# A change to a kernel

A Trainium2 kernel in Tile. Each change is traced through the code before it is run; then its result is given, and at the end why.

## The inputs

From the reference program:

~~~python
kernel_name = 'mk_prb_d1_jaxref_r8_fd708a'
_drawn_inputs = setup_inputs
def setup_inputs(seed: int=0):
    np.random.seed(seed)
    _w = jnp.asarray
    def _L0_attn_setup():
        import jax, jax.numpy as jnp
        import numpy as np
        N_HEADS = 16
        LOCAL_WINDOW = 64
        ROPE_BASE = 10000.0
        def _rotate_half(x):
            x1 = x[..., 0::2]
            x2 = x[..., 1::2]
            return jnp.stack((-x2, x1), axis=-1).reshape(x.shape)
        def _rope_cache(T, hd, dtype):
            half = hd // 2
            inv_freq = 1.0 / ROPE_BASE ** (jnp.arange(half, dtype=dtype) / half)
            t = jnp.arange(T, dtype=dtype)
            freqs = t[:, None] * inv_freq[None, :]
            cos = jnp.repeat(jnp.cos(freqs), 2, axis=-1)
            sin = jnp.repeat(jnp.sin(freqs), 2, axis=-1)
            return (cos, sin)
        key = jax.random.key(seed)
        k1, k2, k3, k4 = jax.random.split(key, 4)
        B, T, C = (2, 256, 128)
        x = jax.random.normal(k1, (B, T, C), dtype=jnp.float32)
        Wqkv = jax.random.normal(k2, (3 * C, C), dtype=jnp.float32) * 0.02
        Wproj = jax.random.normal(k3, (C, C), dtype=jnp.float32) * 0.02
        bproj = jax.random.normal(k4, (C,), dtype=jnp.float32) * 0.02
        return {'x': x, 'Wqkv': Wqkv, 'Wproj': Wproj, 'bproj': bproj}
    _L0_attn_in = _L0_attn_setup()
    def _L0_ffn_setup():
        import jax, jax.numpy as jnp
        import numpy as np
        NUM_EXPERTS = 8
        TOP_K = 2
        D = 128
        H = 4 * D
        B, S = (4, 256)
        key = jax.random.key(seed)
        ks = jax.random.split(key, 8)
        s = 0.02
        return {'x': jax.random.normal(ks[0], (B, S, D), dtype=jnp.float32), 'gate_w': jax.random.normal(ks[1], (NUM_EXPERTS, D), dtype=jnp.float32) * s, 'gate_b': jnp.zeros((NUM_EXPERTS,), dtype=jnp.float32), 'w1': jax.random.normal(ks[2], (NUM_EXPERTS, D, H), dtype=jnp.float32) * s, 'b1': jnp.zeros((NUM_EXPERTS, H), dtype=jnp.float32), 'w2': jax.random.normal(ks[3], (NUM_EXPERTS, H, D), dtype=jnp.float32) * s, 'b2': jnp.zeros((NUM_EXPERTS, D), dtype=jnp.float32)}
    _L0_ffn_in = _L0_ffn_setup()
    _d = {'L0_attn_x': _L0_attn_in['x'], 'L0_attn_Wqkv': _L0_attn_in['Wqkv'], 'L0_attn_Wproj': _L0_attn_in['Wproj'], 'L0_attn_bproj': _L0_attn_in['bproj'], 'L0_ffn_gate_w': _L0_ffn_in['gate_w'], 'L0_ffn_gate_b': _L0_ffn_in['gate_b'], 'L0_ffn_w1': _L0_ffn_in['w1'], 'L0_ffn_b1': _L0_ffn_in['b1'], 'L0_ffn_w2': _L0_ffn_in['w2'], 'L0_ffn_b2': _L0_ffn_in['b2']}
    _x0 = _d['L0_attn_x']
    _d['L0_attn_x'] = jax.random.normal(jax.random.fold_in(jax.random.key(seed), 1), (32, 256, 128), dtype=_x0.dtype)
    del _x0
    return _d
def setup_inputs(seed=0):
    import zlib
    import numpy as np
    out = dict(_drawn_inputs(seed))
    spreads = {'L0_ffn_gate_b': (0.0, 0.1), 'L0_ffn_b1': (0.0, 0.48), 'L0_ffn_b2': (0.0, 0.1)}
    factors = {'L0_attn_Wqkv': 6.39, 'L0_attn_Wproj': 6.27, 'L0_attn_bproj': 2.773}
    for name, (base, spread) in spreads.items():
        noise = np.random.default_rng([zlib.crc32(name.encode()), seed]).standard_normal(out[name].shape)
        drawn = base * np.exp(spread * noise) if base else spread * noise
        out[name] = jnp.asarray(drawn.astype(out[name].dtype))
    for name, factor in factors.items():
        out[name] = (out[name] * factor).astype(out[name].dtype)
    return out
~~~

## The kernel

This version passes the check below. Parts that the changes do not touch are left out, as marked.

~~~python
import math
from contextlib import ExitStack
import numpy as np
import concourse.bass as bass
import concourse.tile as tile
from concourse import mybir
from concourse.masks import make_identity
from concourse._compat import with_exitstack
F32 = mybir.dt.float32
I32 = mybir.dt.int32
BF16 = mybir.dt.bfloat16
AF = mybir.ActivationFunctionType
ALU = mybir.AluOpType
AX = mybir.AxisListType
PSUM = bass.MemoryType.PSUM
P = 128
NH = 16
HD = 8
WIN = 64
T = 256
NE = 8
# ... lines 22 to 24 left out
TB = 512
NT = TB // P
BT = 256
NB = 71
HB = 64
NR = HB + 12
# ... lines 31 to 39 left out
C_ALL = C_BLK + NB
def constants():
# ... lines 42 to 44 left out
    e = np.arange(NE)
    c[:, C_PRE : C_PRE + P] = p[:, None] < p[None, :]
    c[:, C_TIE : C_TIE + NE] = NE - e
    c[:, C_NUM : C_NUM + NE] = e
    c[:, C_BLK : C_BLK + NB] = np.arange(NB)
# ... lines 50 to 59 left out
        at = C_PICK + HB * i
        c[:HB, at : at + HB] = np.eye(HB, dtype=f)
        c[HB + 3 * i : HB + 3 * i + 3, at : at + HB] = 1
    half = HD // 2
    inv = f(1.0) / f(ROPE_BASE) ** (np.arange(half, dtype=f) / f(half))
    freq = np.arange(T, dtype=f)[None, :] * inv[p % 32 // 8][:, None]
    c[:, C_COS : C_COS + T] = np.cos(freq)
    c[:, C_SIN : C_SIN + T] = np.sin(freq)
    return c, np.zeros((P, 2 * P), f)
@with_exitstack
def tile_layer(
    ctx: ExitStack,
    tc: tile.TileContext,
    x: bass.AP,
    wqkv: bass.AP,
    wproj: bass.AP,
    bproj: bass.AP,
    gate_w: bass.AP,
    gate_b: bass.AP,
    w1: bass.AP,
    b1: bass.AP,
    w2: bass.AP,
    b2: bass.AP,
    cst: bass.AP,
    zero: bass.AP,
    out: bass.AP,
):
    nc = tc.nc
    B, _, D = x.shape
    H = w1.shape[2]
    NHC = H // P
    NU = B * T // TB
    NN = NU * NT
    xf = x.rearrange("b t d -> (b t) d")
    of = out.rearrange("b t d -> (b t) d")
    keep = ctx.enter_context(tc.tile_pool(name="keep", bufs=1))
    def kept(name, shape, dtype=F32):
        return keep.tile(shape, dtype, tag=name, name=name)
    ident = kept("ident", [P, P])
    make_identity(nc, ident)
    raw = ExitStack()
    rawp = raw.enter_context(tc.tile_pool(name="raw", bufs=1))
    wqkv_n = rawp.tile([P, 3, D], F32, tag="wqkv_n", name="wqkv_n")
    nc.sync.dma_start(out=wqkv_n, in_=wqkv.rearrange("(t p) c -> p t c", p=P))
    c = kept("c", [P, C_ALL])
    nc.scalar.dma_start(out=c, in_=cst)
    gw_n = rawp.tile([NE, D], F32, tag="gw_n", name="gw_n")
    nc.scalar.dma_start(out=gw_n, in_=gate_w)
    gb = kept("gb", [P, NE])
    nc.scalar.dma_start(out=gb, in_=gate_b.partition_broadcast(P))
    xs = []
    for u in range(NU):
        xu = kept(f"x{u}", [P, NT, D])
        nc.sync.dma_start(
            out=xu, in_=xf[u * TB : (u + 1) * TB, :].rearrange("(n p) d -> p n d", p=P)
        )
        xs.append(xu)
    wproj_n = rawp.tile([P, D], F32, tag="wproj_n", name="wproj_n")
    nc.scalar.dma_start(out=wproj_n, in_=wproj)
    b1_n = rawp.tile([NE * NHC, P], F32, tag="b1_n", name="b1_n")
    nc.scalar.dma_start(out=b1_n, in_=b1.rearrange("e (c p) -> (e c) p", p=P))
    bproj_b = kept("bproj_b", [P, D])
    nc.scalar.dma_start(out=bproj_b, in_=bproj.partition_broadcast(P))
    xs_d = tc.dram_tile([NB * BT, D], F32, name="xs_d")
# ... lines 124 to 132 stand in the diff
    wT = kept("wT", [P, 3, D])
    wrT = kept("wrT", [P, 2, D])
# ... lines 135 to 141 stand in the diff
    slot = kept("slot", [P, NN, 2], I32)
    exps = kept("exps", [1, NB], I32)
    b1_b = kept("b1_b", [P, NB, NHC])
    xnT = [kept(f"xnT{u}", [P, TB]) for u in range(NU)]
    with tc.tile_pool(name="ps_0", bufs=2, space=PSUM) as ps_0, raw:
        def setup(name):
            return ps_0.tile([P, 512], F32, tag="setup", name=name)
        pw = setup("pw")
        for t in range(3):
            nc.tensor.transpose(pw[:, t * D : (t + 1) * D], wqkv_n[:, t, :], ident)
        nc.vector.tensor_copy(wT[:, 2, :], pw[:, 2 * D : 3 * D])
        for t in range(2):
            natural = pw[:, t * D : (t + 1) * D].rearrange(
                "p (i s d) -> p i d s", i=4, s=4
            )
            pairs = wT[:, t, :].rearrange("p (i m two s) -> p i m two s", i=4, m=4, two=2)
            rpairs = wrT[:, t, :].rearrange("p (i m two s) -> p i m two s", i=4, m=4, two=2)
            nc.vector.tensor_copy(
                wT[:, t, :].rearrange("p (i d s) -> p i d s", i=4, d=HD), natural
# ... lines 161 to 164 left out
        nc.tensor.matmul(pw2[:, 0:NE], lhsT=gw_n, rhs=ident[0:NE, 0:NE], start=True, stop=True)
        nc.vector.tensor_copy(gwT, pw2[:, 0:NE])
        pw3 = setup("pw3")
        nc.tensor.transpose(pw3[:, 0:D], wproj_n, ident)
        nc.vector.tensor_copy(wpT, pw3[:, 0:D])
        pw4 = setup("pw4")
        n1 = NE * NHC
        nc.tensor.matmul(pw4[:, 0:n1], lhsT=b1_n, rhs=ident[0:n1, 0:n1], start=True, stop=True)
        nc.vector.tensor_copy(b1T, pw4[:, 0:n1])
    mq = kept("mq", [P, 2, 2 * HB], BF16)
    nc.vector.tensor_copy(
        mq, c[:, C_MQ : C_MQ + 4 * HB].rearrange("p (n k) -> p n k", n=2)
    )
    unit = kept("unit", [P, P], BF16)
    nc.vector.tensor_copy(unit, ident)
    unit2 = kept("unit2", [P, HB], BF16)
    nc.vector.tensor_copy(unit2[0:HB, :], ident[0:HB, 0:HB])
    nc.vector.tensor_copy(unit2[HB:P, :], ident[HB:P, HB:P])
    pick_i = kept("pick_i", [NR, 4, HB], BF16)
    nc.vector.tensor_copy(
# ... lines 185 to 229 stand in the diff
        def wide(a):
            return a.unsqueeze(2).to_broadcast([P, NN, NE])
        def col(at, n=NE):
            return c[:, at : at + n].unsqueeze(1).to_broadcast([P, NN, n])
        def highest(w, name):
            m = temp(f"m{name}", [P, NN])
            nc.vector.tensor_reduce(m, w, AX.X, ALU.max)
            oh = temp(f"oh{name}", [P, NN, NE])
            nc.vector.tensor_tensor(oh, w, wide(m), ALU.is_equal)
            yield
            nc.vector.tensor_mul(oh, oh, col(C_TIE))
            t = temp("t", [P, NN])
            nc.vector.tensor_reduce(t, oh, AX.X, ALU.max)
            yield
            nc.vector.tensor_tensor(oh, oh, wide(t), ALU.is_equal)
            return m, oh
        m0, oh0 = yield from highest(w_all, "0")
        rest = temp("rest", [P, NN, NE])
        nc.vector.scalar_tensor_tensor(rest, oh0, NEG, w_all, ALU.mult, ALU.add)
        m1, oh1 = yield from highest(rest, "1")
        ex = temp("ex", [P, NN])
        nc.vector.tensor_sub(ex, m1, m0)
        nc.scalar.activation(ex, ex, AF.Exp)
        den = temp("den", [P, NN])
        nc.vector.tensor_scalar_add(den, ex, 1.0)
        nc.vector.reciprocal(wts[:, :, 0], den)
        nc.vector.tensor_mul(wts[:, :, 1], wts[:, :, 0], ex)
        yield
        both = temp("both", [P, NN, NE])
        nc.vector.tensor_add(both, oh0, oh1)
        ones = temp("ones", [P, P])
        nc.gpsimd.memset(ones, 1.0)
        flat = both.rearrange("p n e -> p (n e)")
        pre = misc("pre")
# ... lines 264 to 271 stand in the diff
                yield
            nc.vector.tensor_tensor_scan(
                incl[:, :, e], ones[:, 0:NN], tot[:, :, e], 0.0, ALU.mult, ALU.add
            )
        yield
        count = incl[:, NN - 1, :]
        nb_i = temp("nb_i", [P, NE], I32)
        nc.vector.tensor_scalar_add(nb_i, count, float(BT - 1))
        nc.vector.tensor_single_scalar(
            nb_i, nb_i, BT.bit_length() - 1, ALU.arith_shift_right
        )
        nb = temp("nb", [P, NE])
        nc.vector.tensor_copy(nb, nb_i)
        upto = temp("upto", [P, NE])
        nc.vector.tensor_tensor_scan(upto, ones[:, 0:NE], nb, 0.0, ALU.mult, ALU.add)
# ... lines 287 to 295 stand in the diff
        at = temp("at", [P, NN, 2])
        for k, oh in enumerate((oh0, oh1)):
            yield
            nc.vector.tensor_mul(oh, oh, row)
            nc.vector.tensor_reduce(at[:, :, k], oh, AX.X, ALU.add)
        nc.vector.tensor_copy(slot, at)
        def blocks(a):
            return a.unsqueeze(1).to_broadcast([P, NB, NE])
        blk = c[:, C_BLK : C_BLK + NB].unsqueeze(2).to_broadcast([P, NB, NE])
        yield
        ohb = temp("ohb", [P, NB, NE])
        past = temp("past", [P, NB, NE])
        nc.vector.tensor_tensor(ohb, blk, blocks(first), ALU.is_ge)
        nc.vector.tensor_tensor(past, blk, blocks(upto), ALU.is_lt)
        nc.vector.tensor_mul(ohb, ohb, past)
        yield
        num = temp("num", [P, NB])
        nc.vector.tensor_mul(past, ohb, blocks(c[:, C_NUM : C_NUM + NE]))
        nc.vector.tensor_reduce(num, past, AX.X, ALU.add)
        nc.vector.tensor_copy(exps, num[0:1, :])
        b1e = b1T.rearrange("p (o e k) -> p o k e", o=1, e=NE)
        for k in range(NHC):
            yield
            nc.vector.tensor_mul(past, ohb, b1e[:, :, k, :].to_broadcast([P, NB, NE]))
            nc.vector.tensor_reduce(b1_b[:, :, k], past, AX.X, ALU.add)
    spread = []
    def spread_tile(n):
        for k in range(2):
            spread.append(
                nc.gpsimd.indirect_dma_start(
                    out=xs_d,
                    out_offset=bass.IndirectOffsetOnAxis(ap=slot[:, n, k : k + 1], axis=0),
                    in_=xns[n // NT][:, n % NT, :],
# ... lines 329 to 339 stand in the diff
                nc.gpsimd.memset(vst, 1.0)
                self.vsts.append(vst)
                km = fixed.tile([P, 4, HB + T], F32, tag=f"km{n}", name=f"km{n}")
                nc.gpsimd.memset(km, 0.0)
                self.kms.append(km)
                qm = fixed.tile([P, 4, T], F32, tag=f"qm{n}", name=f"qm{n}")
                nc.gpsimd.memset(qm, 0.0)
                self.qms.append(qm)
            for n in range(2):
                pair = []
                for o, kinds in enumerate(((own, nxt, own, nxt), (non, own, nxt, own))):
                    rs = fixed.tile([NR, 4, T], BF16, tag=f"rs{n}{o}", name=f"rs{n}{o}")
                    for j, kind in enumerate(kinds):
                        nc.vector.tensor_copy(
                            rs[0:HB, :, j * HB : (j + 1) * HB],
                            c[0:HB, kind].unsqueeze(1).to_broadcast([HB, 4, HB]),
                        )
                    pair.append(rs)
                self.rss.append(pair)
            self.qk = {}
            self.seqs = {}
        def misc(self, name, dtype=F32):
            return self.ps_m.tile(
                [P, 2048 // mybir.dt.size(dtype)], dtype, tag="misc", name=name
            )
        def project(self, u, t):
# ... lines 366 to 377 stand in the diff
            self.qk[u, t] = ra
        def alone(self, z, t):
            a = self.qk[z // 2, t][:, z % 2, :]
            to = (self.qms, self.kms)[t][z % 3]
            at = HB * t
            for s in range(4):
                nc.sync.dma_start(out=to[s::4, s, at : at + T], in_=a[s::4, :])
        def v(self, z):
            u, t0 = z // 2, z % 2 * T
            pv = self.misc(f"pv{z}")
            for n in range(2):
                nc.tensor.matmul(
                    pv[:, n * P : (n + 1) * P],
# ... lines 391 to 446 stand in the diff
            mx = self.seqs[z]["mx"]
            pc = self.work.tile([P, 2, 4, 4, 3], BF16, tag="pc", name=f"pc{z}")
            at = [pc[:, :, :, :, n].rearrange("p m s i -> p m i s") for n in range(3)]
            rest = self.work.tile([P, 2, 4, 4], F32, tag="rest", name=f"rest{z}")
            nc.vector.tensor_copy(at[0], mx)
            nc.vector.tensor_sub(rest, mx, at[0])
            nc.vector.tensor_copy(at[1], rest)
            nc.vector.tensor_sub(at[2], rest, at[1])
            self.seqs[z]["pc"] = pc
        def parts_rows(self, z):
            pc = self.seqs[z]["pc"]
            pm = self.misc(f"pm{z}", BF16)
            for s in range(4):
                for m in range(2):
                    nc.tensor.transpose(
# ... lines 462 to 543 stand in the diff
                    po[:, n * D : (n + 1) * D], lhsT=yT[:, n * P : (n + 1) * P], rhs=wpT,
                    start=True, stop=True,
# ... lines 546 to 595 stand in the diff
        tc.tile_pool(name="small", bufs=2) as small,
# ... lines 597 to 628 stand in the diff
    for i in done:
        tc.declare_no_dep(i, group="spread", reason="rows of their own")
    made = []
    with (
        tc.tile_pool(name="wt", bufs=3) as wt,
        tc.tile_pool(name="hid", bufs=2) as hid,
        tc.tile_pool(name="io", bufs=3) as io,
        tc.tile_pool(name="ps_h", bufs=4, space=PSUM) as ps_h,
        tc.tile_pool(name="ps_t", bufs=2, space=PSUM) as ps_t,
        tc.tile_pool(name="ps_o", bufs=2, space=PSUM) as ps_o,
        tc.manual_schedule(engines={mybir.EngineType.SP}),
    ):
        def load(b):
            e = nc.sync.value_load(exps[0:1, b : b + 1], min_val=0, max_val=NE - 1)
            x = io.tile([P, 2, D], F32, tag="xg", name=f"xg{b}")
            nc.sync.dma_start(out=x, in_=xs_d[b * BT : (b + 1) * BT, :].rearrange("(p n) d -> p n d", n=2))
            a = wt.tile([P, H], F32, tag="w1", name=f"w1_{b}")
            nc.sync.dma_start(out=a, in_=w1[bass.ds(e, 1), :, :].rearrange("o d h -> (o d) h"))
            z = wt.tile([P, NHC, D], F32, tag="w2", name=f"w2_{b}")
            nc.sync.dma_start(
                out=z, in_=w2[bass.ds(e, 1), :, :].rearrange("o (k p) d -> p (o k) d", p=P)
            )
            bias = wt.tile([P, D], F32, tag="b2", name=f"b2_{b}")
            nc.sync.dma_start(out=bias, in_=b2[bass.ds(e, 1), :].to_broadcast([P, D]))
            return x, a, z, bias
        def up(b, x, a):
            pt = ps_t.tile([P, BT], F32, tag="pt", name=f"pxg{b}")
            for n in range(2):
                nc.tensor.transpose(pt[:, n * P : (n + 1) * P], x[:, n, :], ident)
            xT = io.tile([P, BT], F32, tag="xT", name=f"xgT{b}")
            nc.vector.tensor_copy(xT, pt)
            h = hid.tile([P, NHC, BT], F32, tag="h", name=f"h{b}")
            for k in range(0, NHC, 2):
                ph = ps_h.tile([P, 2, BT], F32, tag="ph", name=f"ph{b}_{k}")
# ... lines 663 to 667 left out
                for j in range(2):
                    nc.scalar.activation(
                        h[:, k + j, :], ph[:, j, :], AF.Gelu, bias=b1_b[:, b, k + j : k + j + 1]
                    )
            return h
        def down(b, h, z, bias):
            po = ps_o.tile([P, 2, D], F32, tag="po", name=f"po{b}")
# ... lines 675 to 678 left out
                        start=(k == 0), stop=(k == NHC - 1),
                    )
            y = io.tile([P, 2, D], F32, tag="y", name=f"yg{b}")
            nc.vector.tensor_add(y, po, bias.unsqueeze(1).to_broadcast([P, 2, D]))
            made.append(
                nc.sync.dma_start(
                    out=ys_d[b * BT : (b + 1) * BT, :].rearrange("(p n) d -> p n d", n=2), in_=y
                )
            )
        last, ahead = None, [load(0), load(1)]
        for b in range(NB):
            x, a, z, bias = ahead.pop(0)
            h = up(b, x, a)
            if last is not None:
                down(*last)
            if b + 2 < NB:
# ... lines 695 to 701 stand in the diff
            for k in range(2):
                nc.gpsimd.indirect_dma_start(
# ... lines 704 to 709 stand in the diff
            nc.vector.scalar_tensor_tensor(
                r[:, j, :], y[:, j, 0, :], wts[:, n, 0:1], xs[u][:, j, :], ALU.mult, ALU.add
            )
# ... lines 713 to 736 stand in the diff
]
_OUTS = [((32, 256, 128), "float32")]
def kernel(**inputs):
    import concourse.bacc as _bacc
    import concourse.tile as _tile
    from concourse.bass_utils import run_bass_kernel_spmd as _run
    nc = _bacc.Bacc("TRN2", target_bir_lowering=False, num_devices=1)
    arrays, args = {}, []
    given = {name: np.ascontiguousarray(inputs[name]) for name in _INS}
    given["const_cols"], given["const_experts"] = constants()
    for name, a in given.items():
        arrays[f"in_{name}_dram"] = a
        args.append(
            nc.dram_tensor(
                f"in_{name}_dram", a.shape, mybir.dt.from_np(a.dtype), kind="ExternalInput"
            ).ap()
        )
    for i, (shape, dtype) in enumerate(_OUTS):
        dt = mybir.dt.from_np(np.dtype(dtype))
        args.append(nc.dram_tensor(f"out_{i}_dram", shape, dt, kind="ExternalOutput").ap())
# ... lines 757 to 760 left out
~~~

## The check

Each version is built for the chip and then run in the instruction-level simulator with its race detector on. The run must end, and the outputs must be finite and agree with the reference within bounds. A version can fail by a data race, a semaphore race, a deadlock, NaN or inf, wrong values, a read of memory that it has not written, or a refusal by the build. The simulator fills memory that was never written with NaN and refuses most reads of bytes that still belong to an earlier tile. Tile gives a tile its slot at its first write; tiles of one tag take their slots in the order in which the code first writes them, while other ready work may be reordered; a deadlock over slots is found when the kernel is built. The race detector takes semaphore waits and drains, with what follows from them, as order. Queue order serves between TensorE's matmuls and transposes, except in the row-tile case below; on another engine it does not order a compute instruction's write after an earlier compute instruction's read, whatever the distance. It also counts as data races, when nothing orders them, two engines on one PSUM bank and 32-partition quadrant, reads included; two matmuls from different row tiles of one tiling mode into one bank and quadrant; and two Pool instructions in which different Q7 cores both read or both write the same 16 partitions, the cores being counted from each operand's start partition. A wait on an engine's compute instruction covers its earlier compute instructions. Most reads of SBUF or PSUM bytes last written under another tensor's name are refused, padding included.

## Change 1, to the kernel above

~~~diff
--- before.py
+++ after.py
@@ -124,9 +124,11 @@
     ys_d = tc.dram_tile([NB * BT, D], F32, name="ys_d")
     nought = rawp.tile([P, 2 * D], F32, tag="nought", name="nought")
     nc.sync.dma_start(out=nought, in_=zero)
-    for n in range(NB):
+    for n in range(0, NB, 8):
+        m = min(8, NB - n)
         nc.sync.dma_start(
-            out=xs_d[n * BT : (n + 1) * BT, :].rearrange("(p n) d -> p (n d)", n=2), in_=nought
+            out=xs_d[n * BT : (n + m) * BT, :].rearrange("(j p n) d -> p j (n d)", j=m, n=2),
+            in_=nought.unsqueeze(1).to_broadcast([P, m, 2 * D]),
         )
     cos = c[:, C_COS : C_COS + T].unsqueeze(1).to_broadcast([P, 2, T])
     sin = c[:, C_SIN : C_SIN + T].unsqueeze(1).to_broadcast([P, 2, T])
@@ -135,7 +137,7 @@
     gwT = kept("gwT", [P, NE])
     wpT = kept("wpT", [P, D])
     b1T = kept("b1T", [P, NE * NHC])
-    nhalf = kept("nhalf", [P, 4 * NT])
+    nhalf = kept("nhalf", [P, NT])
     nc.gpsimd.memset(nhalf, -0.5)
     w_all = kept("w_all", [P, NN, NE])
     wts = kept("wts", [P, NN, 2])
@@ -185,45 +187,43 @@
         pick_i, c[0:NR, C_PICK : C_PICK + 4 * HB].rearrange("p (i k) -> p i k", i=4)
     )
     own, nxt, non = (slice(C_MK + HB * n, C_MK + HB * (n + 1)) for n in range(3))
-    def norm(us, small, misc):
-        n4 = len(us) * NT
-        st = small.tile([P, n4, 6], F32, tag="st", name=f"st{us[0]}")
-        mv = small.tile([P, n4, 2], F32, tag="mv", name=f"mv{us[0]}")
-        for n in range(n4):
-            nc.vector.bn_stats(st[:, n, :], xs[us[n // NT]][:, n % NT, :])
+    def norm(u, small, misc):
+        st = small.tile([P, NT, 6], F32, tag="st", name=f"st{u}")
+        mv = small.tile([P, NT, 2], F32, tag="mv", name=f"mv{u}")
+        for n in range(NT):
+            nc.vector.bn_stats(st[:, n, :], xs[u][:, n, :])
             nc.vector.bn_aggr(mv[:, n, :], st[:, n, :])
-        ve = small.tile([P, n4], F32, tag="ve", name=f"ve{us[0]}")
+        ve = small.tile([P, NT], F32, tag="ve", name=f"ve{u}")
         nc.vector.tensor_scalar_add(ve, mv[:, :, 1], EPS)
-        rstd = small.tile([P, n4], F32, tag="rstd", name=f"rstd{us[0]}")
-        nc.gpsimd.tensor_tensor(rstd, ve, nhalf[:, 0:n4], ALU.pow)
-        off = small.tile([P, n4], F32, tag="off", name=f"off{us[0]}")
+        rstd = small.tile([P, NT], F32, tag="rstd", name=f"rstd{u}")
+        nc.gpsimd.tensor_tensor(rstd, ve, nhalf, ALU.pow)
+        yield
+        off = small.tile([P, NT], F32, tag="off", name=f"off{u}")
         nc.vector.scalar_tensor_tensor(off, mv[:, :, 0], -1.0, rstd, ALU.mult, ALU.mult)
-        for u in us:
-            xn = xns[u]
-            for n in range(NT):
-                m = (u - us[0]) * NT + n
-                nc.scalar.activation(
-                    xn[:, n, :], xs[u][:, n, :], AF.Identity,
-                    bias=off[:, m : m + 1], scale=rstd[:, m : m + 1],
-                )
-            nc.gpsimd.tensor_add(
-                xs[u], xs[u], bproj_b.unsqueeze(1).to_broadcast([P, NT, D])
-            )
-            pt = misc(f"pt{u}")
-            for n in range(NT):
-                nc.tensor.transpose(pt[:, n * P : (n + 1) * P], xn[:, n, :], ident)
-            nc.vector.tensor_copy(xnT[u], pt)
-            pg = misc(f"pg{u}")
-            for n in range(NT):
-                nc.tensor.matmul(
-                    pg[:, n * NE : (n + 1) * NE], lhsT=xnT[u][:, n * P : (n + 1) * P],
-                    rhs=gwT, start=True, stop=True,
-                )
-            nc.vector.tensor_add(
-                w_all[:, u * NT : (u + 1) * NT, :],
-                pg[:, 0 : NT * NE].rearrange("p (n e) -> p n e", e=NE),
-                gb.unsqueeze(1).to_broadcast([P, NT, NE]),
-            )
+        xn = xns[u]
+        for n in range(NT):
+            nc.scalar.activation(
+                xn[:, n, :], xs[u][:, n, :], AF.Identity,
+                bias=off[:, n : n + 1], scale=rstd[:, n : n + 1],
+            )
+        nc.gpsimd.tensor_add(xs[u], xs[u], bproj_b.unsqueeze(1).to_broadcast([P, NT, D]))
+        yield
+        pt = misc(f"pt{u}")
+        for n in range(NT):
+            nc.tensor.transpose(pt[:, n * P : (n + 1) * P], xn[:, n, :], ident)
+        nc.scalar.copy(xnT[u], pt)
+        yield
+        pg = misc(f"pg{u}")
+        for n in range(NT):
+            nc.tensor.matmul(
+                pg[:, n * NE : (n + 1) * NE], lhsT=xnT[u][:, n * P : (n + 1) * P],
+                rhs=gwT, start=True, stop=True,
+            )
+        nc.vector.tensor_add(
+            w_all[:, u * NT : (u + 1) * NT, :],
+            pg[:, 0 : NT * NE].rearrange("p (n e) -> p n e", e=NE),
+            gb.unsqueeze(1).to_broadcast([P, NT, NE]),
+        )
     def route(rt, misc):
         def temp(name, shape, dtype=F32):
             return rt.tile(shape, dtype, tag=name, name=name)
@@ -264,8 +264,10 @@
         nc.tensor.matmul(pre, lhsT=c[:, C_PRE : C_PRE + P], rhs=flat, start=True, stop=True)
         tot = misc("tot")
         nc.tensor.matmul(tot, lhsT=ones, rhs=flat, start=True, stop=True)
-        pre = pre.rearrange("p (n e) -> p n e", e=NE)
-        tot = tot.rearrange("p (n e) -> p n e", e=NE)
+        row = temp("rest", [P, NN, NE])
+        nc.scalar.copy(row.rearrange("p n e -> p (n e)"), pre)
+        nc.scalar.copy(flat, tot)
+        tot = both
         incl = temp("incl", [P, NN, NE])
         for e in range(NE):
             if e % 4 == 0:
@@ -287,9 +289,8 @@
         first = temp("first", [P, NE])
         nc.vector.tensor_sub(first, upto, nb)
         yield
-        row = temp("rest", [P, NN, NE])
-        nc.vector.tensor_sub(row, incl, tot)
-        nc.vector.tensor_add(row, pre, row)
+        nc.vector.tensor_add(row, incl, row)
+        nc.vector.tensor_sub(row, row, tot)
         nc.vector.scalar_tensor_tensor(
             row, first.unsqueeze(1).to_broadcast([P, NN, NE]), float(BT), row, ALU.mult, ALU.add
         )
@@ -329,11 +330,12 @@
                     in_offset=None,
                 )
             )
+    EN = mybir.EngineType
+    IN_ORDER = {EN.PE, EN.DVE, EN.Activation, EN.SP}
     class Attention:
         def __init__(self, us, pools):
             self.us = us
-            self.work, self.ps_m, self.ps_y, ps_s, fixed = pools
-            self.ss = ps_s.tile([P, 4, 2, 2, P], F32, tag="ss", name="ss")
+            self.work, self.ps_m, self.ps_y, self.ps_s, fixed = pools
             self.vsts, self.kms, self.qms, self.rss = [], [], [], []
             for n in range(3):
                 vst = fixed.tile([P, 3, 4, 2, 32], F32, tag=f"vst{n}", name=f"vst{n}")
@@ -366,12 +368,12 @@
             name = "qk"[t]
             a = self.misc(f"p{name}{u}")
             nc.tensor.matmul(a, lhsT=wT[:, t, :], rhs=xnT[u], start=True, stop=True)
+            b = self.misc(f"pr{name}{u}")
+            nc.tensor.matmul(b, lhsT=wrT[:, t, :], rhs=xnT[u], start=True, stop=True)
             ra = self.work.tile(
                 [P, 2, T], F32, tag=f"{name}T", name=f"{name}T{u}", bufs=2 + t
             )
             nc.vector.tensor_mul(ra, a.rearrange("p (b t) -> p b t", t=T), cos)
-            b = self.misc(f"pr{name}{u}")
-            nc.tensor.matmul(b, lhsT=wrT[:, t, :], rhs=xnT[u], start=True, stop=True)
             rb = self.work.tile([P, 2, T], F32, tag="rot", name=f"rot{name}{u}")
             nc.vector.tensor_mul(rb, b.rearrange("p (b t) -> p b t", t=T), sin)
             nc.gpsimd.tensor_add(ra, ra, rb)
@@ -391,56 +393,57 @@
                     lhsT=xnT[u][:, t0 + n * P : t0 + (n + 1) * P],
                     rhs=wT[:, 2, :], start=True, stop=True,
                 )
-            vst = self.vsts[z % 3]
-            flat = vst.rearrange("p n i o k -> p (n i o k)")
-            step = flat.ap[-1][0]
-            to = bass.AP(
-                tensor=flat.tensor, offset=flat.offset,
-                ap=[flat.ap[0], [512 * step, 2], [64 * step, 4], [48 * step, 2], [step, 16]],
-            )
-            for n in range(2):
+            for rows, tiles, frm in (
+                (slice(0, P), slice(0, 2), slice(0, 2)),
+                (slice(0, HB), slice(2, 3), slice(1, 2)),
+                (slice(HB, P), slice(2, 3), slice(0, 1)),
+            ):
+                flat = self.vsts[z % 3][rows, tiles].rearrange("p n i o k -> p (n i o k)")
+                step = flat.ap[-1][0]
+                n = tiles.stop - tiles.start
                 nc.scalar.copy(
-                    bass.AP(tensor=to.tensor, offset=to.offset + 512 * step * n,
-                            ap=[to.ap[0]] + [list(x) for x in to.ap[2:]]),
-                    pv[:, n * P : (n + 1) * P].rearrange("p (i o k) -> p i o k", o=2, k=16),
-                )
-            for n, rows in ((2, slice(0, HB)), (0, slice(HB, P))):
-                nc.sync.dma_start(
-                    out=vst[rows, 1, :, :, :].rearrange("p i o k -> p (i o k)"),
-                    in_=vst[rows, n, :, :, :].rearrange("p i o k -> p (i o k)"),
-                )
-        def high(self, z, m, o):
+                    bass.AP(
+                        tensor=flat.tensor, offset=flat.offset,
+                        ap=[flat.ap[0], [64 * step, 4 * n], [48 * step, 2], [step, 16]],
+                    ),
+                    pv[rows, frm.start * P : frm.stop * P].rearrange(
+                        "p (i o k) -> p i o k", o=2, k=16
+                    ),
+                )
+        def high(self, z, m, ip):
             q, km = self.qk[z // 2, 0][:, z % 2, :], self.kms[z % 3]
-            ps = self.ss[:, :, 0, :, :]
+            ps = self.ps_s.tile([P, 2, 4, P], F32, tag="sh", name=f"sh{z}_{m}{ip}")
             def masks():
-                for i in range(4):
-                    half = slice(HB * (i % 2), HB * (i % 2) + HB)
+                for ii in range(2):
+                    half = slice(HB * ii, HB * ii + HB)
                     for h in range(2):
                         which = 0 if m == 0 and h == 0 else 1
                         nc.tensor.matmul(
-                            ps[HB * h : HB * h + HB, i, :, :],
+                            ps[HB * h : HB * h + HB, ii, :, :],
                             lhsT=unit2[half, :],
-                            rhs=mq[half, which, :].unsqueeze(1).to_broadcast([HB, 2, 2 * HB]),
+                            rhs=mq[half, which, :].unsqueeze(1).to_broadcast([HB, 4, 2 * HB]),
                             start=True, stop=False, skip_group_check=True,
                         )
             def scores():
                 for h in range(2):
                     t = 2 * m + h
-                    for i in range(4):
-                        r = slice(32 * i, 32 * i + 32)
+                    for ii in range(2):
+                        r = slice(32 * (2 * ip + ii), 32 * (2 * ip + ii) + 32)
                         nc.tensor.matmul(
-                            ps[HB * h : HB * h + HB, i, :, :],
+                            ps[HB * h : HB * h + HB, ii, :, :],
                             lhsT=q[r, t * HB : (t + 1) * HB],
-                            rhs=km[r, 2 * o : 2 * o + 2, t * HB : (t + 2) * HB],
+                            rhs=km[r, :, t * HB : (t + 2) * HB],
                             start=False, stop=True, skip_group_check=True,
                         )
+                        yield
             def drain():
-                if (m, o) == (0, 0):
+                if (m, ip) == (0, 0):
                     self.seqs[z] = dict(
                         mx=self.work.tile([P, 2, 4, 4], F32, tag="mx", name=f"mx{z}")
                     )
                 nc.vector.tensor_reduce(
-                    self.seqs[z]["mx"][:, m, :, 2 * o : 2 * o + 2], ps, AX.X, ALU.max, negate=True
+                    self.seqs[z]["mx"][:, m, 2 * ip : 2 * ip + 2, :], ps, AX.X, ALU.max,
+                    negate=True,
                 )
             return masks, scores, drain
         def parts(self, z):
@@ -462,82 +465,78 @@
                         pm[HB:NR, s * T + m * P : s * T + m * P + P],
                         pc[:, m, s, :, :].rearrange("p i n -> p (i n)"), unit,
                     )
-            rs = self.rss[z % 2]
-            nc.scalar.copy(
-                rs[0][HB:NR, :, :], pm[HB:NR, :].rearrange("p (s t) -> p s t", s=4)
-            )
-            nc.sync.dma_start(out=rs[1][HB:NR, :, :], in_=rs[0][HB:NR, :, :])
-        def less(self, z, n, o):
+            for rs in self.rss[z % 2]:
+                nc.scalar.copy(
+                    rs[HB:NR, :, :], pm[HB:NR, :].rearrange("p (s t) -> p s t", s=4)
+                )
+        def less(self, z, n, ip):
             k, qm, rs = self.qk[z // 2, 1][:, z % 2, :], self.qms[z % 3], self.rss[z % 2]
-            ps = self.ss[:, :, 1, :, :]
-            hs = slice(2 * o, 2 * o + 2)
+            ps = self.ps_s.tile([P, 2, 4, P], F32, tag="sl", name=f"sl{z}_{n}{ip}")
             def masks():
-                for i in range(4):
+                for ii in range(2):
                     for e in range(2):
                         nc.tensor.matmul(
-                            ps[HB * e : HB * e + HB, i, :, :],
-                            lhsT=pick_i[:, i, :], rhs=rs[e][:, hs, n * P : (n + 1) * P],
+                            ps[HB * e : HB * e + HB, ii, :, :],
+                            lhsT=pick_i[:, 2 * ip + ii, :],
+                            rhs=rs[e][:, :, n * P : (n + 1) * P],
                             start=True, stop=False, skip_group_check=True,
                         )
             def scores():
                 does = ((0, 0, 0, P), (1, 1, HB, P)) if n == 0 else (
                     (0, 2, 0, P), (1, 1, 0, HB), (1, 3, HB, P))
                 for e, kt, lo, hi in does:
-                    for i in range(4):
-                        r = slice(32 * i, 32 * i + 32)
+                    for ii in range(2):
+                        r = slice(32 * (2 * ip + ii), 32 * (2 * ip + ii) + 32)
                         nc.tensor.matmul(
-                            ps[HB * e : HB * e + HB, i, :, lo:hi],
+                            ps[HB * e : HB * e + HB, ii, :, lo:hi],
                             lhsT=k[r, kt * HB : (kt + 1) * HB],
-                            rhs=qm[r, hs, n * P + lo : n * P + hi],
+                            rhs=qm[r, :, n * P + lo : n * P + hi],
                             start=False, stop=True, skip_group_check=True,
                         )
+                        yield
             def drain():
-                pr = self.work.tile([P, 4, 2, P], F32, tag="pr", name=f"pr{z}_{n}{o}")
+                pr = self.work.tile([P, 2, 4, P], F32, tag="pr", name=f"pr{z}_{n}{ip}", bufs=3)
                 nc.scalar.activation(pr, ps, AF.Exp, scale=1.0 / math.sqrt(HD))
-                self.seqs[z]["pr", n, o] = pr
+                self.seqs[z]["pr", n, ip] = pr
             return masks, scores, drain
-        def values(self, z, n, o):
-            if o == 0:
-                self.seqs[z]["py", n] = self.ps_y.tile(
-                    [P, 4, P], F32, tag="y", name=f"y{z}_{n}"
-                )
-            py, pr = self.seqs[z]["py", n], self.seqs[z]["pr", n, o]
-            for tile_, lo, hi in ((0, 0, P),) if n == 0 else ((1, 0, HB), (2, HB, P)):
-                for i in range(4):
-                    nc.tensor.matmul(
-                        py[32 * i : 32 * i + 32, 2 * o : 2 * o + 2, lo:hi],
-                        lhsT=self.vsts[z % 3][:, tile_, i, o, :],
-                        rhs=pr[:, i, :, lo:hi],
-                        start=True, stop=True, skip_group_check=True,
-                    )
-            if o == 1:
-                self.divide(z, n)
-        def divide(self, z, n):
+        def values(self, z, n):
             q = self.seqs[z]
+            py = self.ps_y.tile([P, 4, P], F32, tag="y", name=f"y{z}_{n}")
+            for tile_, lo, hi in ((0, 0, P),) if n == 0 else ((2, 0, HB), (1, HB, P)):
+                for o in range(2):
+                    for i in range(4):
+                        nc.tensor.matmul(
+                            py[32 * i : 32 * i + 32, 2 * o : 2 * o + 2, lo:hi],
+                            lhsT=self.vsts[z % 3][:, tile_, i, o, :],
+                            rhs=q["pr", n, i // 2][:, i % 2, 2 * o : 2 * o + 2, lo:hi],
+                            start=True, stop=True, skip_group_check=True,
+                        )
             if n == 0:
-                q["yT"] = self.work.tile([P, T], F32, tag="yT", name=f"yT{z}")
-            yt = self.work.tile([P, 4, 4, 32], F32, tag="yt", name=f"yt{z}_{n}")
-            flat = yt.rearrange("p s n k -> p (s n k)")
-            nc.vector.transpose(flat, q["py", n].rearrange("p s t -> p (s t)"))
+                q["yt"] = self.work.tile([P, 4, 8, 32], F32, tag="yt", name=f"yt{z}", bufs=1)
+            nc.vector.transpose(
+                q["yt"][:, :, 4 * n : 4 * n + 4, :].rearrange("p s n k -> p s (n k)"), py
+            )
+        def divide(self, z):
+            flat = self.seqs[z]["yt"].rearrange("p s n k -> p (s n k)")
             step = flat.ap[-1][0]
             def view(at, ap):
                 return bass.AP(
                     tensor=flat.tensor, offset=flat.offset + at * step,
                     ap=[flat.ap[0]] + [[x * step, y] for x, y in ap],
                 )
-            rc = self.work.tile([P, 4, 4], F32, tag="rc", name=f"rc{z}_{n}")
-            nc.vector.reciprocal(rc, view(30, [(120, 4), (32, 4)]))
-            yn = self.work.tile([P, 4, 4, HD], F32, tag="yn", name=f"yn{z}_{n}")
+            rc = self.work.tile([P, 4, 8], F32, tag="rc", name=f"rc{z}")
+            nc.vector.reciprocal(rc, view(30, [(248, 4), (32, 8)]))
+            yn = self.work.tile([P, 8, 4, HD], F32, tag="yn", name=f"yn{z}", bufs=1)
             nc.vector.tensor_mul(
                 yn.rearrange("p n s d -> p s n d"),
-                view(0, [(136, 4), (32, 4), (1, HD)]),
-                rc.unsqueeze(3).to_broadcast([P, 4, 4, HD]),
-            )
-            nc.vector.transpose(
-                q["yT"][:, n * P : (n + 1) * P], yn.rearrange("p n s d -> p (n s d)")
-            )
+                view(0, [(264, 4), (32, 8), (1, HD)]),
+                rc.unsqueeze(3).to_broadcast([P, 4, 8, HD]),
+            )
+            yT = self.work.tile([P, T], F32, tag="yT", name=f"yT{z}")
+            nc.vector.transpose(yT, yn.rearrange("p n s d -> p (n s d)"))
+            self.seqs[z]["yT"] = yT
         def end(self, z):
-            u, b, yT = z // 2, z % 2, self.seqs[z]["yT"]
+            u, b, yT = z // 2, z % 2, self.seqs.pop(z)["yT"]
             po = self.misc(f"pj{z}")
             for n in range(2):
                 nc.tensor.matmul(
@@ -546,50 +545,56 @@
                 )
             xb = xs[u][:, 2 * b : 2 * b + 2, :]
             nc.vector.tensor_add(xb, po[:, 0 : 2 * D].rearrange("p (n d) -> p n d", d=D), xb)
-            del self.seqs[z]
         def run(self, beside):
             us = self.us
             first, stop = 2 * us[0], 2 * us[-1] + 2
-            for t in range(2):
+            for t in (1, 0):
                 self.project(us[0], t)
             self.alone(first, 1)
-            held = None
-            for z in range(first, stop + 2):
+            for z in range(first, stop + 4):
+                def live(y):
+                    return first <= y < stop
                 for r in range(4):
-                    m, o = r // 2, r % 2
-                    hi = self.high(z, m, o) if z < stop else None
+                    hi = self.high(z, r // 2, r % 2) if live(z) else None
                     lz, ln = (z - 2, 1) if r < 2 else (z - 1, 0)
-                    lo = self.less(lz, ln, o) if first <= lz < stop else None
+                    lo = self.less(lz, ln, 1 - r % 2) if live(lz) else None
                     both = [w for w in (hi, lo) if w is not None]
                     for w in both:
                         w[0]()
-                    for w in both:
-                        w[1]()
+                    going = [w[1]() for w in both]
+                    while going:
+                        going = [g for g in going if next(g, going) is not going]
                     for w in both:
                         w[2]()
-                    if held is not None:
-                        self.values(*held)
-                        held = None
-                    if lo is not None:
-                        held = (lz, ln, o)
-                    if r == 0 and first <= z - 1 < stop:
-                        self.parts_rows(z - 1)
-                    if z < stop:
-                        if r == 0:
+                    u = z // 2 + 1
+                    if r == 0:
+                        if live(z - 2):
+                            self.values(z - 2, 0)
+                        if live(z - 1):
+                            self.parts_rows(z - 1)
+                    if r == 1:
+                        if live(z):
                             self.v(z)
-                        u = z // 2 + 1
-                        if z % 2 == 1 and u in us and r < 2:
-                            self.project(u, r)
-                        if r == 2 and z + 1 < stop:
+                        if live(z - 3):
+                            self.end(z - 3)
+                        if z % 2 == 1 and live(z) and u in us:
+                            self.project(u, 0)
+                        if live(z) and live(z + 1):
                             self.alone(z + 1, 1)
-                        if r == 2:
+                    if r == 2:
+                        if live(z - 2):
+                            self.values(z - 2, 1)
+                            self.divide(z - 2)
+                        if live(z):
                             self.alone(z, 0)
-                    if r == 3 and z < stop:
-                        self.parts(z)
-                    if r == 3 and first <= z - 2 < stop:
-                        self.end(z - 2)
-                    beside(z, r)
-            assert held is None
+                    if r == 3:
+                        if live(z):
+                            self.parts(z)
+                        if z % 2 == 0 and live(z) and u in us:
+                            self.project(u, 1)
+                    next(beside, None)
+            for _ in beside:
+                pass
     NA = 9
     with (
         tc.tile_pool(name="xnp", bufs=1) as xnp,
@@ -597,32 +602,32 @@
         tc.tile_pool(name="rt", bufs=1) as rt,
     ):
         xns = [xnp.tile([P, NT, D], F32, tag=f"xn{u}", name=f"xn{u}") for u in range(NU)]
-        todo = list(range(1, NU))
-        state = {}
-        def beside(a, z, r):
-            if todo:
-                norm([todo.pop(0)], small, a.misc)
-            elif "route" not in state:
-                state["route"] = route(rt, a.misc)
-                state["tiles"] = list(range(NN))
-            elif state["route"] is not None:
-                if next(state["route"], "end") == "end":
-                    state["route"] = None
-            elif state["tiles"]:
-                for n in range(2):
-                    if state["tiles"]:
-                        spread_tile(state["tiles"].pop(0))
+        def sort(misc):
+            going = []
+            for u in range(1, NU):
+                going.append(norm(u, small, misc))
+                going = [g for g in going if next(g, going) is not going]
+                yield
+            while going:
+                going = [g for g in going if next(g, going) is not going]
+                yield
+            yield from route(rt, misc)
+            for n in range(NN):
+                spread_tile(n)
+                if n % 2:
+                    yield
         with (
             tc.tile_pool(name="fixed", bufs=1) as fixed,
             tc.tile_pool(name="work", bufs=2) as work,
             tc.tile_pool(name="ps_m", bufs=2, space=PSUM) as ps_m,
             tc.tile_pool(name="ps_s", bufs=1, space=PSUM) as ps_s,
             tc.tile_pool(name="ps_y", bufs=2, space=PSUM) as ps_y,
+            tc.manual_schedule(engines=IN_ORDER),
         ):
             a = Attention(list(range(NA)), (work, ps_m, ps_y, ps_s, fixed))
-            norm([0], small, a.misc)
-            a.run(lambda z, r: beside(a, z, r))
-        assert not state["tiles"]
+            for _ in norm(0, small, a.misc):
+                pass
+            a.run(sort(a.misc))
     done = [i.ins for i in spread]
     for i in done:
         tc.add_to_no_dep_group("spread", i)
@@ -695,7 +700,7 @@
                 ahead.append(load(b + 2))
             last = (b, h, z, bias)
         down(*last)
-    fin = ctx.enter_context(tc.tile_pool(name="fin", bufs=2))
+    fin = ctx.enter_context(tc.tile_pool(name="fin", bufs=3))
     def collect(u):
         y = fin.tile([P, NT, 2, D], F32, tag="yc", name=f"yc{u}")
         for j in range(NT):
@@ -704,6 +709,9 @@
                     out=y[:, j, k, :], out_offset=None, in_=ys_d,
                     in_offset=bass.IndirectOffsetOnAxis(ap=slot[:, u * NT + j, k : k + 1], axis=0),
                 )
+            yield
+        yield
+        yield
         r = fin.tile([P, NT, D], F32, tag="r", name=f"r{u}")
         for j in range(NT):
             n = u * NT + j
@@ -713,24 +721,30 @@
             nc.vector.scalar_tensor_tensor(
                 r[:, j, :], y[:, j, 1, :], wts[:, n, 1:2], r[:, j, :], ALU.mult, ALU.add
             )
+            yield
         nc.sync.dma_start(
             out=of[u * TB : (u + 1) * TB, :].rearrange("(n p) d -> p n d", p=P), in_=r
         )
-    left = list(range(NU))
+    def collect_all():
+        going = []
+        for u in range(NU):
+            going.append(collect(u))
+            for _ in range(NT):
+                going = [g for g in going if next(g, going) is not going]
+                yield
+        while going:
+            going = [g for g in going if next(g, going) is not going]
+            yield
     with (
         tc.tile_pool(name="fixed", bufs=1) as fixed,
         tc.tile_pool(name="work", bufs=2) as work,
         tc.tile_pool(name="ps_m", bufs=2, space=PSUM) as ps_m,
         tc.tile_pool(name="ps_s", bufs=1, space=PSUM) as ps_s,
         tc.tile_pool(name="ps_y", bufs=2, space=PSUM) as ps_y,
+        tc.manual_schedule(engines=IN_ORDER),
     ):
         a = Attention(list(range(NA, NU)), (work, ps_m, ps_y, ps_s, fixed))
-        def after(z, r):
-            if r == 3 and left and (left[0] < NA or 2 * left[0] + 1 <= z - 2):
-                collect(left.pop(0))
-        a.run(after)
-    for u in left:
-        collect(u)
+        a.run(collect_all())
 _INS = [
     "L0_attn_x", "L0_attn_Wqkv", "L0_attn_Wproj", "L0_attn_bproj", "L0_ffn_gate_w",
     "L0_ffn_gate_b", "L0_ffn_w1", "L0_ffn_b1", "L0_ffn_w2", "L0_ffn_b2",
~~~

### Trace

1. Hunks in order.
- Zero fill of `xs_d`: 71 DMAs become 9, with a broadcast source.
- `nhalf` shrinks to `[P, NT]`.
- `norm` becomes a four-stage generator for one `u` (tags st, mv, ve, rstd, off, plus misc).
- `route`: `pre` and `tot` are copied out of PSUM; `row` is allocated earlier under tag "rest".
- `Attention`: `ss` is replaced by per-call "sh" and "sl" tiles.
- `project`: both matmuls precede the multiplies.
- `v`: three ScalarE copies replace two copies and two DMAs.
- `high`, `parts_rows`, `less`, `values`, `divide`, `end`: split by `ip`; `pr` gets bufs=3, `yt` and `yn` bufs=1.
- `run`: new order. `sort`, `collect` and `collect_all` become generators; "fin" gets bufs=3; PE, DVE, ACT and SP use manual order.

2. Zero fill. Starts are 0, 8, ..., 64; the last has m = min(8, 7) = 7, so the end is block 71. `"(j p n) d -> p j (n d)"` yields [128, m, 256], matching `nought.unsqueeze(1).to_broadcast([P, m, 2 * D])`. Every destination row is named once, and only the source repeats, which the Trainium skill's DMA page allows. The SBUF partition stays dim 0. Closed.

3. PSUM space. `[P, 2, 4, P]` fp32 is 4096 B, or 2 banks. sh and sl take 4, ps_m 2 and ps_y 2, making 8 of 8. It fits exactly.

4. Do row tiles collide in a bank? `ps[..., ii, :, :]` is 512 fp32, one bank per `ii`. Masks in `high` use rows 64·ii into bank ii; scores use rows 32(2ip+ii) into bank ii. Within one tiling mode the two row tiles therefore land in different banks. The next `ip` puts rows 64 and 96 into the same banks, but it is a new tile of a one-buffer tag, so its first matmul waits for the drain, which itself waited for the earlier scores. `less` masks use all 76 rows, and its scores follow the same bank rule. Interleaving `high` and `less` scores mixes only sh and sl banks.

5. Accumulation. Each mask writes 512 columns of one bank on 64 partitions with `start=True`; `first_mm` clears that bank on just those quadrants (Trainium skill, PSUM page). Scores then add with `start=False`. Ranges: `km` column (t+2)·64 ≤ 320 = HB+T, and `qm` ends at 256. In `values`, every matmul has `start=True` and its columns are written once per quadrant, so clearing bits loses nothing.

6. `v`. Tile stride is 256 elements and i stride 64, so `[64 * step, 4 * n]` walks two tiles with 8 steps. o stride 48 puts o=1 at columns 16..31 of its 32, leaving the memset ones elsewhere. Tile 2 gets rows 0..63 from half 1 and rows 64..127 from half 0: the old tile 1. Old tile 2 is now tile 1, and `values` names `(2, 0, HB), (1, HB, P)`. Consistent. v(z) reuses vsts[z%3], last read by values(z-3, ·) in trip z-1.

7. `yt`. Strides are s 256, n 32. Values for s sit at 256s+8s = 264s; the ones at 256s+30-8s = 248s+30, giving columns 30, 22, 14, 6. Columns 30 and 22 are ones for o=0, 14 and 6 for o=1. `yn` flattens to 8 blocks of 32, giving yT columns 32·block + a in token order. The 32×32 transpose now writes `[P, 4, 128]` with a 256 stride from a contiguous PSUM `[P, 4, 128]`; rows are whole blocks. The Trainium skill gives 32×32 blocks but does not say how a strided 3-D output is treated; some doubt stays.

8. Trip order, z=2. r0: less(0,1,ip1), values(0,0), parts_rows(1). r1: less(0,1,ip0). r2: less(1,0,ip1), values(0,1), divide(0). r3: less(1,0,ip0). values(0,0) reads tiles drained in trip 1, r2 and r3. end(0) comes at z=3 r1, after divide(0). At the end, stop-1 is divided in trip stop+1 and ended in trip stop+2; the range reaches stop+3.
Slots of `pr`: at r0 two n=0 tiles plus one new make 3, then values frees two; at r2 two n=1 tiles plus one again make 3. No first write needs a later release. kT: at even z r3 the live ones are u-1, u and u+1, equal to `2 + t` = 3. qT needs 2. rss[(z-1)%2] is written at r0 while less(z-2) reads the other parity.

9. Is xnT[1] written before `project(1, 1)` at z=0 r3? Beside steps: r0 runs norm(1) stage 1, r1 stage 2, r2 stage 3 with `nc.scalar.copy(xnT[u], pt)`. The projection comes in r3, before that round's beside call. It holds by one round. xnT[0] comes from the exhausted norm(0). `mv` and `rstd` are last read in stage 2, so two buffers serve: norm(u-1) stage 2 runs ahead of norm(u) stage 1. misc tiles are drained before each yield, and `project` holds two at once, equal to bufs.

10. `route`. NN·NE = 512, so `pre` fits `row`. "rest" has one buffer; its earlier tile is last read inside `highest(rest, "1")`, already issued. `nc.scalar.copy(flat, tot)` overwrites `both` after both matmuls read it, and `tot` itself depends on the second. `row = incl + pre - tot` equals the old sum, in exact small integers.

11. `collect` against `end`. collect(u) first reads xs on its seventh step, index 4u+6, which is trip 18+u+1, r2. end(2u+1) runs in trip 2u+4, r1. u=9: 28 against 22. u=15: trip 34 r2 against trip 34 r1. The read follows the write by one round, and Tile orders the rest. Collected u below 9 were finished earlier. yc(u) lives for steps 4u to 4u+9; u+2 begins at 4u+8, so three are live; u+3 begins at 4u+12.

12. SBUF space in the first run, per partition. Columns of `c` from the printed slices: 128+8+8+71+192+256+256+256+256 = 1431, or 5728 B padded. keep: ident 512, c 5728, gb 32, xs 32768, bproj 512, wT and wrT 2560, gwT, wpT and b1T 672, nhalf 32, w_all 2048, wts and slot 1024, exps 288, b1_b 1152, xnT 32768, the four bf16 constants 1408: 81504. xnp 32768. fixed: vst 9216, km 15360, qm 12288, rs 8192: 45056. work: q, k and rot 14336, pr 12288, yt 4096, yn 1024, yT 2048, mx, pc, rest and rc 1152: 34944. rt about 17504, small 448. Total about 212224 against about 212,800 (224 − 16 KiB, less a little that is reserved). About 600 B remain; an allocation in an omitted line could exceed it, and the printed ones fit. The second run drops xnp and rt for an 18 KiB fin, so it is smaller.

13. `parts_rows` writes both rs tiles by ScalarE at partitions 64..75 from bf16 PSUM, an allowed read. Manual order on four engines follows program order, and steps 8, 9 and 11 found every slot release earlier in it. All Pool operands start at partition 0.

14. Weighing. No race, misread or slot cycle was found. The narrowest points are the space margin, the strided transpose, and the u=15 read of `xs[u]`. That last is the riskiest moved read, and it closes with `if live(z - 3): self.end(z - 3)` at r1 ahead of the r2 beside step. The forecast is a pass, with a build refusal as the main alternative.

Verdict before the run: it passes the check (chance of passing: 75 in 100).

### Result

The version passed the check. It also gave the right result on a Trainium2 chip.

## Why change 1 passed

A near version deadlocked:

~~~text
DeadlockException: Deadlock detected!
Tile pm5_1729 (needed by I-1730, InstMatmult from kernel.py::463) is waiting for a slot of tag 'misc' of pool 'ps_m' (bufs=2); all of that tag's slots are held by pre_1689, tot_1691.
If the tiles on a line above must be live at the same time, raise bufs= for their tag or give some of them another tag.
  line 770, in kernel: with _tile.TileContext(nc) as tc:
~~~

From that version to this one:

~~~diff
--- before.py
+++ after.py
@@ -265,6 +265,8 @@
         tot = misc("tot")
         nc.tensor.matmul(tot, lhsT=ones, rhs=flat, start=True, stop=True)
-        pre = pre.rearrange("p (n e) -> p n e", e=NE)
-        tot = tot.rearrange("p (n e) -> p n e", e=NE)
+        row = temp("rest", [P, NN, NE])
+        nc.scalar.copy(row.rearrange("p n e -> p (n e)"), pre)
+        nc.scalar.copy(flat, tot)
+        tot = both
         incl = temp("incl", [P, NN, NE])
         for e in range(NE):
@@ -288,7 +290,6 @@
         nc.vector.tensor_sub(first, upto, nb)
         yield
-        row = temp("rest", [P, NN, NE])
-        nc.vector.tensor_sub(row, incl, tot)
-        nc.vector.tensor_add(row, pre, row)
+        nc.vector.tensor_add(row, incl, row)
+        nc.vector.tensor_sub(row, row, tot)
         nc.vector.scalar_tensor_tensor(
             row, first.unsqueeze(1).to_broadcast([P, NN, NE]), float(BT), row, ALU.mult, ALU.add
~~~

The easiest place to break it was the two-slot `misc` tag under `tc.manual_schedule(engines=IN_ORDER)`. `route` is a generator, so a PSUM tile still unread at a `yield` keeps its slot while `Attention.run` writes the next `misc` tile.

By count, `route` takes `pre` and `tot` in the beside step of z=5, r=3 and yields at e=0. The next `misc` tile in code order is `parts_rows(5)` at z=6, r=0: `pm5`, the tile the message names, with both slots "held by pre_1689, tot_1691". In the near version the scans read `tot` and the `row` lines read `pre` only after later yields. Those DVE reads therefore follow attention's DVE work in the fixed order, while PE stands at `pm5`. The rest of the cycle, DVE waiting on PE work behind `pm5`, is likely; the message names only the slot wait.

`nc.scalar.copy(row.rearrange("p n e -> p (n e)"), pre)` and `nc.scalar.copy(flat, tot)` stand before that yield, so both slots are released ahead of `pm5`. The deciding rule comes from the message and the code: under a manual engine order, when all of a tag's slots are held, a holder needs its last use, in its own engine's order, ahead of the next first write and of the work that waits for that write or for work behind it.

The kernel before the change also held both tiles across yields. Its attention blocks had no `manual_schedule`, so, likely, the DVE reads could be moved earlier.

The trace in hindsight. The step that decided it was step 9: "misc tiles are drained before each yield". That is the property the near version lacks. It did not quote `route`'s two copies, and step 10 tested them for the `rest` slot, the overwrite of `both` and the values, not for the `misc` slots. Step 14 ranked the `xs[u]` read riskiest; the near run points to the `misc` slots.

Step 1 is false in listing `parts_rows`, `values`, `divide` and `end` as split by `ip`: in the diff only `high` and `less` take `ip`.

Step 13 is false in "steps 8, 9 and 11 found every slot release": those steps follow `pr`, kT, qT, rss, `mv`, `rstd`, `misc` and yc, but not mx, pc, rot, yt, yn or yT.

Step 12's total recounts to 212224, with about 600 B left. It and step 13's Pool claim rest partly on left-out lines. The build settles the space doubt; the simulator and chip results settle step 7's strided transpose for this kernel.

To carry over. When a change puts interleaved generators under a manual engine order, check that each tile of a shared PSUM tag has its last read issued before the `yield` after which the other party writes that tag.
